# A change to a kernel

A Trainium2 kernel in raw Bass. Each change is traced through the code before it is run; then its result is given, and at the end why.

## The inputs

From the reference program:

~~~python
kernel_name = 'mk_adaln_d1_jaxref_r8_61d2ea'
~~~

The reference program's inputs, by name, type and shape:

~~~text
L0_attn_x: float32 [4, 512, 128]
L0_attn_Wd_q_w: float32 [128, 64]
L0_attn_Wd_q_b: float32 [64]
L0_attn_Wu_q_w: float32 [64, 128]
L0_attn_Wu_q_b: float32 [128]
L0_attn_Wq_r_w: float32 [64, 128]
L0_attn_Wq_r_b: float32 [128]
L0_attn_Wk_r_w: float32 [128, 128]
L0_attn_Wk_r_b: float32 [128]
L0_attn_Wd_kv_w: float32 [128, 64]
L0_attn_Wd_kv_b: float32 [64]
L0_attn_Wu_k_w: float32 [64, 128]
L0_attn_Wu_k_b: float32 [128]
L0_attn_Wu_v_w: float32 [64, 128]
L0_attn_Wu_v_b: float32 [128]
L0_attn_Wo_w: float32 [128, 128]
L0_attn_Wo_b: float32 [128]
L0_ffn_Wg: float32 [128, 8]
L0_ffn_W1: float32 [8, 128, 512]
L0_ffn_b1: float32 [8, 512]
L0_ffn_W2: float32 [8, 512, 128]
L0_ffn_b2: float32 [8, 128]
L0_c: float32 [4, 128]
L0_wmod: float32 [128, 768]
~~~

## The kernel

This version passes the check below. Parts that the changes do not touch are left out, as marked.

~~~python
import numpy as np
import concourse.bass as bass
from concourse import mybir
from contextlib import ExitStack
NB, L, D = 4, 512, 128
NT = NB * L
NH, HD = 16, 8
DC = 64
TC = L // 128
NS = NB * NH // 4
NE, FF, CAP = 8, 512, 2
TOP = NT * CAP // NE
FC = FF // 128
SC = TOP // 128
SCALE = 1.0 / 12.0
# ... lines 16 to 21 stand in the diff
EXACT = 10
EXP_BANKS = [(4, 5)[n] if n < 2 else (4, 5, 7)[(n + 1) % 3] for n in range(2 * 2 * TC)]
TURN_BANKS, LAST_TURN = (0, 2), 2
A_BANKS = (0, 3)
CHUNKS, SLOT_BANK = ((0, 2), (2, NE)), (2, 6)
M_GA, M_SB, M_CB, M_GB = range(4)
def build(nc, t, out):
# ... lines 29 to 32 left out
    ds = bass.ds
    qs_dram = nc.dram_tensor("q_parts", [NB, len(PART_Q), 2, HD, 8, L], bf16, kind="Internal").ap()
    ks_dram = nc.dram_tensor("k_parts", [NB, len(PART_Q), 2, HD, 8, L], bf16, kind="Internal").ap()
    rows_dram = nc.dram_tensor("rows", [NT, HW], fp32, kind="Internal").ap()
    ctx = ExitStack()
    with ctx:
        def sb(name, shape, dt=fp32):
            return ctx.enter_context(nc.sbuf_tensor(name, shape, dt))
        def sem(name):
            return ctx.enter_context(nc.semaphore(name))
# ... lines 43 to 50 stand in the diff
        cos_t = sb("cos_t", [D, L])
        sin_t = sb("sin_t", [D, L])
        wo = sb("wo", [D, D])
        wg = sb("wg", [D, NE])
        ident = sb("ident", [128, 128])
        se = sb("se", [D, 4, NB])
        modcol = sb("modcol", [D, 4, NB])
        modrow = sb("modrow", [128, NB, 4 * D])
        wo_g = sb("wo_g", [D, NB, D])
# ... lines 60 to 65 stand in the diff
        Vall = sb("Vall", [128, NB, 4, TC, 32])
        QB, KB = (sb(n, [128, 4, 2, L], bf16) for n in ("QB", "KB"))
# ... lines 68 to 70 left out
        big = sb("big", [128, 2 * 4 * TC * L])
        PT = big[:, :].rearrange("p (u j c q) -> p u j c q", u=2, j=4, c=TC)
        VA = sb("VA", [128, 2, TC, 4, 32])
# ... lines 74 to 76 left out
        def carve():
            at = [0]
            def view(*shape, dt=fp32):
                n = int(np.prod(shape)) * (4 if dt in (fp32, i32) else 2) // 4
                v = big[:, at[0]:at[0] + n]
                at[0] += n
                assert at[0] <= 2 * 4 * TC * L
                v = v if dt == fp32 else v.bitcast(dt)
                names = "abcd"[:len(shape)]
                return v.rearrange(f"p ({' '.join(names)}) -> p {' '.join(names)}", **dict(zip(names, shape)))
# ... lines 87 to 93 stand in the diff
        def flat(buf, letters):
            axes = " ".join(letters)
            return buf[:].rearrange(f"p {axes} -> p ({axes})")
        x2 = X
        aT = flat(QB, "abt")[:, 0:4 * L].bitcast(fp32).rearrange("p (u t) -> p u t", t=L)
        xn2 = flat(KB, "abt")[:, 0:4 * L].bitcast(fp32).rearrange("p (u c d) -> p u c d", u=2, c=TC)
# ... lines 100 to 102 left out
        sgn, mag = (rw_place[:, i * 2 * NB * D:(i + 1) * 2 * NB * D].rearrange("p (b j d) -> p b j d", b=NB, j=2)
# ... lines 104 to 108 left out
        view = carve()
# ... lines 110 to 123 left out
        view = carve()
# ... lines 125 to 129 left out
        iota32, tok16 = sb("iota32", [128, 32], fp16), sb("tok16", [128, NSEG], fp16)
        tok32, warm = sb("tok32", [128, NSEG]), sb("warm", [128, 1])
# ... lines 132 to 143 stand in the diff
        s_kad, s_kh, s_kr, s_km, s_kl = (sem(n) for n in ("s_kad", "s_kh", "s_kr", "s_km", "s_kl"))
        s_qh, s_qr, s_qm, s_ql = (sem(n) for n in ("s_qh", "s_qr", "s_qm", "s_ql"))
        w_k = [sem(f"w_k{u}") for u in range(2)]
        w_q = [sem(f"w_q{u}") for u in range(2)]
        s_one = sem("s_one")
        s_gate = sem("s_gate")
        l_g = [sem(f"l_g{r}") for r in range(4)]
        l_e = [sem(f"l_e{r}") for r in range(4)]
        s_mx, s_mxd, s_mt, s_mn, s_pp, s_parts = (
            sem(n) for n in ("s_mx", "s_mxd", "s_mt", "s_mn", "s_pp", "s_parts"))
        s_sc, s_ex, s_va, s_pv, s_oe, s_ot, s_rs, s_no = (
            sem(n) for n in ("s_sc", "s_ex", "s_va", "s_pv", "s_oe", "s_ot", "s_rs", "s_no"))
        s_prep, s_gp, s_xb = sem("s_prep"), sem("s_gp"), sem("s_xb")
        s_aT, s_aTe, s_y, s_x2 = (sem(n) for n in ("s_aT", "s_aTe", "s_y", "s_x2"))
        s_st2, s_v2, s_r2, s_xn2, s_xm2, s_h2 = (
            sem(n) for n in ("s_st2", "s_v2", "s_r2", "s_xn2", "s_xm2", "s_h2"))
        s_h2t, s_h2e, s_lg, s_gl, s_ge, s_g1, s_g = (
            sem(n) for n in ("s_h2t", "s_h2e", "s_lg", "s_gl", "s_ge", "s_g1", "s_g"))
        s_gr = sem("s_gr")
        w_out, w_row = sem("w_out"), sem("w_row")
        w_gb = sem("w_gb")
        l_top = sem("l_top")
        s_cnt, s_tot, s_cand, s_sig, s_sel, s_selp, s_tk = (
            sem(n) for n in ("s_cnt", "s_tot", "s_cand", "s_sig", "s_sel", "s_selp", "s_tk"))
        s_one_a, s_one_t = sem("s_one_a"), sem("s_one_t")
        s_tok = sem("s_tok")
        s_next, s_reach, s_found = sem("s_next"), sem("s_reach"), sem("s_found")
        s_one_ab, s_slot, s_idx, s_ones = sem("s_one_ab"), sem("s_slot"), sem("s_idx"), sem("s_ones")
        l_w1 = [sem(f"l_w1_{u}") for u in range(2)]
        l_w2 = [sem(f"l_w2_{u}") for u in range(2)]
        g_in = [sem(f"g_in{u}") for u in range(2)]
        w_sc = [sem(f"w_sc{u}") for u in range(2)]
        s_gt, s_gx, s_gg, s_up, s_gelu, s_dn, s_yb, s_yo = (
            sem(n) for n in ("s_gt", "s_gx", "s_gg", "s_up", "s_gelu", "s_dn", "s_yb", "s_yo"))
        block = ctx.enter_context(nc.Block())
        def max_bank(u, n):
            return 2 * ((u + n + (n >= TC)) % 2)
        @block.sync
# ... lines 182 to 215 stand in the diff
                        b = slice(q, q + 1) if isinstance(q, int) else ds(q, 1)
                        src = part[b, :, half, :, 2 * r:2 * r + 2, :]
                        rows = slice(64 * half, 64 * half + PR)
                        sp.dma_start(buf[rows, r], src.rearrange("o j d i t -> (o j) d (i t)")).then_inc(l_g[r], 16)
            def load_max(s, r):
                sp.wait_ge(s_parts, s + 1)
                for half in range(2):
                    for p in range(3):
                        at = 64 * half + PR + p
                        sp.dma_start(QB[at:at + 1, r].rearrange("p i q -> p (i q)"),
                                     mxp[8 * half:8 * half + 8, r % 2, p, :]).then_inc(l_e[r], 16)
            def step(q, r, more_group=True):
                s = q * 4 + r
                if more_group:
                    sp.wait_ge(s_sc, 16 * s)
                    load_group(q + (r + 3) // 4, (r + 3) % 4)
                load_max(s + 1, (r + 1) % 4)
            store_parts(0, 0)
            sp.wait_ge(s_one, 1)
# ... lines 235 to 242 stand in the diff
            load_max(0, 0)
            load_group(0, 3)
            for u in range(2):
                sp.wait_ge(w_k[u], 16 + 96)
                sp.wait_ge(w_q[u], 16 + 96)
            step(0, 0, more_group=False)
# ... lines 249 to 256 left out
            sp.wait_ge(s_gate, 2)
            for b in range(NB):
                sp.dma_start(
                    rows_dram[b * L:(b + 1) * L, D + NE:HW].rearrange("(c p) d -> p c d", p=128),
                    modrow[:, b:b + 1, M_GB * D:(M_GB + 1) * D].to_broadcast([128, TC, D])).then_inc(w_gb, 16)
            for b in range(NB):
                sp.wait_ge(s_x2, b + 1)
                sp.dma_start(out[b].rearrange("(c p) d -> p c d", p=128),
                             x2[:, b * TC:(b + 1) * TC, :]).then_inc(w_out, 16)
            sp.wait_ge(s_gr, NB)
            sp.wait_ge(s_h2, NB)
            sp.dma_start(rows_dram[:, 0:D + NE].rearrange("(n p) d -> p n d", p=128), rw[:]).then_inc(w_row, 16)
            def load_expert(e, u):
                if isinstance(e, int):
                    a, b = t["w1"][e], t["w2"][e]
                else:
                    a = t["w1"][ds(e, 1)].rearrange("o h f -> (o h) f")
                    b = t["w2"][ds(e, 1)].rearrange("o f h -> (o f) h")
                    sp.wait_ge(s_up, (e - 1) * FC)
                sp.dma_start(w1s[:, u, :], a).then_inc(l_w1[u], 16)
                if not isinstance(e, int):
                    sp.wait_ge(s_dn, (e - 1) * 2)
                sp.dma_start(w2s[:, u, :, :], b.rearrange("(c p) h -> p c h", p=128)).then_inc(l_w2[u], 16)
            load_expert(0, 0)
            load_expert(1, 1)
            with sp.Fori(1, NE // 2) as it:
                for u in range(2):
                    load_expert(it * 2 + u, u)
        @block.gpsimd
        def _(pool):
            for s_ in (s_kt, s_qt, s_kf, s_u, s_qad, s_qf):
                pool.sem_inc(s_, 1)
# ... lines 289 to 304 stand in the diff
            def parts_q(b, u, more=True):
                pool.wait_ge(s_qad, b + 2)
                pool.wait_ge(s_u, b + 2)
                nc.gpsimd.tensor_tensor(qf[:], qad[:], qu[:], ALU.add).then_inc(s_qf, 1)
                pool.wait_ge(s_qf, b + 2)
                pool.wait_ge(s_qh, b + 1)
                nc.gpsimd.tensor_tensor(qr[:], qf[:], qp[:, u, 0, :], ALU.subtract).then_inc(s_qr, 1)
                if more:
                    rotate_q(b + 1)
                pool.wait_ge(s_qm, b + 1)
                nc.gpsimd.tensor_tensor(qp[:, u, 2, :], qr[:], qp[:, u, 1, :], ALU.subtract).then_inc(s_ql, 1)
            rotate_q(0)
            with pool.Fori(0, NB // 2 - 1) as it:
                parts_q(it * 2, 0)
                parts_q(it * 2 + 1, 1)
            parts_q(NB - 2, 0)
            parts_q(NB - 1, 1, more=False)
            pool.wait_ge(s_prep, 2)
            def values(s, u):
# ... lines 324 to 333 stand in the diff
                pool.wait_ge(s_mn, s + 1)
                pool.sem_inc(s_held, 1)
                nc.gpsimd.tensor_copy(mxp[:, u, 0, :], mxn[:]).then_inc(s_pp, 1)
                pool.wait_ge(s_pp, 3 * s + 1)
                nc.gpsimd.tensor_tensor(mxr[:], mxn[:], mxp[:, u, 0, :], ALU.subtract).then_inc(s_pp, 1)
                pool.wait_ge(s_pp, 3 * s + 2)
                pool.sem_inc(s_held, 1)
                nc.gpsimd.tensor_copy(mxp[:, u, 1, :], mxr[:]).then_inc(s_pp, 1)
# ... lines 342 to 357 stand in the diff
                max_parts(it * 2 + 2, 0)
            values(14, 0)
            max_parts(15, 1)
            def rstd_2(b):
                t4 = slice(b * TC, (b + 1) * TC)
                pool.wait_ge(s_v2, b + 1)
                nc.gpsimd.tensor_tensor(rstd2[:, t4], var2[:, t4], mhalf[:, 0:TC], ALU.pow).then_inc(s_r2, 1)
            def rows_2(b):
                pool.wait_ge(s_xn2, b + 1)
                rows = rw[:, b * TC:(b + 1) * TC, 0:D]
                scale, shift = (modrow[:, b:b + 1, m * D:(m + 1) * D].to_broadcast([128, TC, D]) for m in (M_CB, M_SB))
                nc.gpsimd.tensor_tensor(rows, xn2[:, b % 2], scale, ALU.mult).then_inc(s_xm2, 1)
                pool.wait_ge(s_xm2, b + 1)
                nc.gpsimd.tensor_tensor(rows, rows, shift, ALU.add).then_inc(s_h2, 1)
# ... lines 372 to 394 left out
            def scatter(e):
                if e > 0:
                    pool.wait_ge(w_sc[(e - 1) % 2], (e - 1) // 2 * 64 + 64)
                for c in range(SC):
                    if c % (SC // 2) == 0:
                        pool.wait_ge(s_yo, 2 * e + c // (SC // 2) + 1)
                    pool.indirect_dma_start(
                        out=out_rows, out_offset=bass.IndirectOffsetOnAxis(ap=idx[:, e, c:c + 1], axis=0),
                        in_=ys[:, e % 2, c, :], in_offset=None, compute_op=ALU.add).then_inc(w_sc[e % 2], 16)
# ... lines 404 to 420 left out
        def _(act):
            act.wait_ge(l_c, 32)
# ... lines 423 to 463 stand in the diff
                    act.wait_ge(s_parts, s)
                nc.scalar.activation(mxn[:], ps[0:16, 7, 0:128], ACT.Copy).then_inc(s_mn, 1)
            def out_copy(s):
                act.wait_ge(s_pv, s + 1)
                if not (isinstance(s, int) and s == 0):
                    act.wait_ge(s_ot, s)
                nc.scalar.activation(osb[:], ps[:, 6, :], ACT.Copy).then_inc(s_oe, 1)
            def gates_out(b):
                act.wait_ge(s_gl, b + 1)
                cols = slice(b * TC * NE, (b + 1) * TC * NE)
                nc.scalar.activation(ge[:, cols], ps[:, 1, cols], ACT.Exp, scale=-1.0).then_inc(s_ge, 1)
            def step(s, u, prev=True, more_max=True, last=False):
                for n in range(16):
# ... lines 477 to 485 left out
                    if n == 0 and not (isinstance(s, int) and s < 2):
                        act.wait_ge(s_pv, s - 1)
                    act.wait_ge(s_sc, 16 * s + n + 1)
# ... lines 489 to 494 stand in the diff
            with act.Fori(1, NS // 2 - 1) as it:
                step(it * 2, 0)
                step(it * 2 + 1, 1)
            step(14, 0)
            step(15, 1, more_max=False, last=True)
# ... lines 500 to 502 left out
            nc.scalar.activation(tok32[:], tok16[:], ACT.Copy).then_inc(s_tok, 1)
            act.wait_ge(s_ones, 1)
            nc.scalar.activation(warm[:], ones[:, 0:1], ACT.Gelu)
            for n, (first, last) in enumerate(CHUNKS):
# ... lines 507 to 515 left out
                nc.scalar.activation(slots[0:16, cols], ps[0:16, SLOT_BANK[n], cols], ACT.Copy).then_inc(s_slot, 1)
            act.wait_ge(l_top, 16 * 8)
            def gelu(e, u):
                if not (isinstance(e, int) and e < 2):
                    act.wait_ge(s_dn, (e - 1) * 2)
                for f in range(FC):
                    act.wait_ge(s_up, e * FC + f + 1)
                    bias = b1c[:, e, f:f + 1] if isinstance(e, int) else b1c[:, ds(e, 1), f]
                    nc.scalar.activation(hid[:, u, f, :], ps[:, 1 + f, :], ACT.Gelu, bias=bias).then_inc(s_gelu, 1)
# ... lines 525 to 530 left out
        def _(dve):
            dve.wait_ge(s_silu, 1)
            nc.vector.tensor_scalar_add(se[:, 1, :], se[:, 0, :], 1.0).then_inc(s_silu, 1)
            dve.wait_ge(s_silu, 2)
            nc.vector.reciprocal(se[:, 2, :], se[:, 1, :]).then_inc(s_silu, 1)
            dve.wait_ge(s_silu, 3)
            nc.vector.tensor_tensor(se[:, 3, :], se[:, 2, :], cT[:], ALU.mult).then_inc(s_silu, 1)
            def moments(b):
                t4 = slice(b * TC, (b + 1) * TC)
                dve.wait_ge(l_x[b], 16)
                for n in range(b * TC, (b + 1) * TC):
                    ins = nc.vector.bn_stats(stat[:, n, :], X[:, n, :])
                ins.then_inc(s_stat, 1)
                dve.wait_ge(s_stat, 2 * b + 1)
                for n in range(b * TC, (b + 1) * TC):
# ... lines 546 to 558 stand in the diff
            nc.vector.tensor_copy(modcol[:, 0:4:2, :], cols[:, 0:4:2, :]).then_inc(s_modc, 1)
# ... lines 560 to 598 stand in the diff
                                               op0=ALU.add, op1=ALU.mult)
                nc.vector.scalar_tensor_tensor(out=kss[:], in0=ps[:, 3, :], scalar=bcol[:, 6:7], in1=sin_t[:],
                                               op0=ALU.add, op1=ALU.mult).then_inc(s_kt, 1)
            def parts_k(b, u, more=True):
                dve.wait_ge(s_kt, b + 2)
                nc.vector.tensor_tensor(kad[:], kcs[:], kss[:], ALU.add).then_inc(s_kad, 1)
                dve.wait_ge(s_kad, b + 1)
                dve.wait_ge(s_kc, b + 1)
                nc.vector.scalar_tensor_tensor(out=kf[:], in0=ps[:, 5, :], scalar=bcol[:, 4:5], in1=kad[:],
                                               op0=ALU.add, op1=ALU.add).then_inc(s_kf, 1)
                dve.wait_ge(s_qAB, b + 1)
# ... lines 610 to 612 left out
                nc.vector.scalar_tensor_tensor(out=qss[:], in0=ps[:, 7, :], scalar=bcol[:, 3:4], in1=sin_t[:],
                                               op0=ALU.add, op1=ALU.mult).then_inc(s_qt, 1)
# ... lines 615 to 617 left out
                dve.wait_ge(s_kh, b + 1)
                nc.vector.tensor_tensor(kr[:], kf[:], kp[:, u, 0, :], ALU.subtract).then_inc(s_kr, 1)
# ... lines 620 to 623 left out
                dve.wait_ge(s_km, b + 1)
                nc.vector.tensor_tensor(kp[:, u, 2, :], kr[:], kp[:, u, 1, :], ALU.subtract).then_inc(s_kl, 1)
            def normed(s, bank):
# ... lines 627 to 630 left out
                dst = (An[:, s // 4, :, s % 4, :] if isinstance(s, int) else
# ... lines 632 to 644 left out
            def step(s, u, prev=True, more_max=True):
# ... lines 646 to 650 left out
            def residual(b):
                t4 = range(b * TC, (b + 1) * TC)
# ... lines 653 to 833 left out
            def gated(e, u):
                b2v = b2r[:, e:e + 1, :] if isinstance(e, int) else b2r[:, ds(e, 1), :]
                for h in range(2):
                    tiles = slice(h * SC // 2, (h + 1) * SC // 2)
                    dve.wait_ge(s_dn, e * 2 + h + 1)
                    nc.vector.tensor_tensor(yb[:, u, tiles], ps[:, 5 + h, 0:TOP // 2].rearrange("p (c d) -> p c d", d=D),
                                            b2v.to_broadcast([128, SC // 2, D]), ALU.add).then_inc(s_yb, 1)
# ... lines 841 to 845 left out
                    nc.vector.tensor_tensor(ys[:, u, tiles], yb[:, u, tiles], gg[:, u, tiles],
                                            ALU.mult).then_inc(s_yo, 1)
# ... lines 848 to 860 left out
        def _(pe):
            mm = nc.tensor.matmul
            pe.wait_ge(s_silu, 4)
# ... lines 864 to 922 stand in the diff
                if n == 0:
                    pe.wait_ge(l_g[r], (q + 1) * 64)
                if n == TC + 1:
                    if not (isinstance(s, int) and s < 4):
                        pe.wait_ge(s_no, s - 3)
                elif not (isinstance(s, int) and 8 * s + n < 2):
# ... lines 929 to 934 left out
            def max_turn(s, u):
# ... lines 936 to 938 left out
                nc.tensor.transpose(ps[0:16, 7, 0:128], mx[:, u, :], ident[:]).then_inc(s_mt, 1)
            def exp_unit(q, r, n):
# ... lines 941 to 944 left out
                if n == 4:
                    pe.wait_ge(s_mn, min(s + 2, NS) if isinstance(s, int) else s + 2)
# ... lines 947 to 1019 left out
            def beside_14(n):
                for at, stage, b in ((0, turn_a, 0), (1, turn_a, 1), (2, project, 0), (3, turn_a, 2),
                                     (4, project, 1), (6, project, 2)):
                    if n == at:
                        stage(b)
            warm_x = ones[:].bitcast(bf16)
            def stay_warm(n):
                for _ in range(n):
                    mm(ps[:, 6, 0:256], warm_x[:, 0:128], warm_x, start=True, stop=True)
            def step(q, r, prev=True, prev2=True, more_max=True, turn=True, beside=None):
                s, u = q * 4 + r, r % 2
                for n in range(8):
                    if n == 1 and turn:
                        max_turn(s + 1, 1 - u)
                    if n == 4 and prev2:
# ... lines 1035 to 1037 left out
                    exp_unit(q, r, 2 * n)
                    exp_unit(q, r, 2 * n + 1)
                    if prev:
# ... lines 1041 to 1056 stand in the diff
            step(0, 2)
            step(0, 3)
            with pe.Fori(1, NB - 1) as q:
                for r in range(4):
                    step(q, r)
            step(3, 0)
# ... lines 1063 to 1069 stand in the diff
                    out_turn(13, LAST_TURN)
                if n == 6:
# ... lines 1072 to 1090 left out
            nc.tensor.transpose(ps[:, 3, 0:128], g_en[:].rearrange("p e n -> p (e n)"), ident[:]).then_inc(s_lg, 1)
            pe.wait_ge(l_top, 16 * 8)
            with pe.Fori(0, ROUNDS // 5) as it:
                for v in range(5):
                    pe.wait_ge(s_cnt, it * 5 + v + 1)
# ... lines 1096 to 1136 left out
            def down(e, u):
                pe.wait_ge(s_gelu, e * FC + FC)
                pe.wait_ge(l_w2[u], (e // 2 + 1) * 16)
                for c in range(SC):
                    h, at = c // (SC // 2), c % (SC // 2)
# ... lines 1142 to 1172 left out
def kernel(**inputs):
# ... lines 1174 to 1176 left out
    order = np.array([(8 * half + h8) * HD + d for half in range(2) for d in range(HD) for h8 in range(8)])
    swapped = order ^ 1
    vorder = np.array([(8 * half + 2 * g + i) * HD + d
                       for g in range(4) for i in range(2) for half in range(2) for d in range(HD)])
    none = np.zeros((DC, D), np.float32)
    cos, sin = tables()
    part = np.arange(128)
    seg = part // (128 // NE)
    arrays = {
# ... lines 1186 to 1192 stand in the diff
        "bcol": np.stack([np.concatenate([a["Wd_q_b"], a["Wd_kv_b"]]), a["Wu_q_b"][order], a["Wq_r_b"][order],
                          a["Wq_r_b"][swapped], a["Wu_k_b"][order], a["Wk_r_b"][order], a["Wk_r_b"][swapped]], 1),
        "brow": np.stack([a["Wu_v_b"][vorder], a["Wo_b"]]),
        "cos": cos[order], "sin": sin[order],
        "wo": a["Wo_w"][vorder, :],
# ... lines 1198 to 1203 left out
        "scale_t": np.tile(2.0 ** (2 * np.arange(ROUNDS - 1, -1, -1)), (128, 1)).astype(np.float32),
        "cand_t": np.tile(np.append(np.array([1, 2, 3, 0]) * 4 ** np.arange(ROUNDS - 1, -1, -1)[:, None], [[0] * 4], 0),
                          (128, 1, 1)).astype(np.int32),
        "iota32": np.tile(np.arange(32), (128, 1)).astype(np.float16),
# ... lines 1208 to 1217 left out
~~~

## The check

Each version is built for the chip and then run in the instruction-level simulator with its race detector on. The run must end, and the outputs must be finite and agree with the reference within bounds. A version can fail by a data race, a semaphore race, a deadlock, NaN or inf, wrong values, a read of memory that it has not written, or a refusal by the build. The simulator fills memory that was never written with NaN and refuses most reads of bytes that still belong to an earlier tile.

## Change 1, to the kernel above

~~~diff
--- before.py
+++ after.py
@@ -16,6 +16,7 @@
 EPS = 1e-5
 PART_Q = [0, 0, 0, 1, 1, 2]
 PART_K = [1, 0, 2, 0, 1, 0]
+ONE_PAIR = float(np.uint32(0x3F803F80).view(np.float32))
 PR = 8 * len(PART_Q)
 HW = D + NE + D
 ROUNDS = 15
@@ -43,8 +44,10 @@
         X = sb("X", [128, NB * TC, D])
         cT = sb("cT", [D, NB])
         wmod = sb("wmod", [D, 6 * D])
-        w_x = sb("w_x", [D, 3 * D])
+        w_x = sb("w_x", [D, 2 * D])
         w_ct = sb("w_ct", [128, 5 * D])
+        wdT = sb("wdT", [128, D])
+        wc = sb("wc", [D, 5 * D])
         bcol = sb("bcol", [D, 7])
         bv_row = sb("bv_row", [128, D])
         bo_row = sb("bo_row", [128, D])
@@ -60,6 +63,7 @@
         bo_g = sb("bo_g", [128, NB, D])
         stat = sb("stat", [128, NB * TC, 6])
         mv = sb("mv", [128, NB * TC, 2])
+        negm, nmr = sb("negm", [128, NB * TC]), sb("nmr", [128, NB * TC])
         var = sb("var", [128, NB * TC])
         rstd = sb("rstd", [128, NB * TC])
         mhalf = sb("mhalf", [128, NB * TC])
@@ -87,7 +91,7 @@
             return view
         view = carve()
         xn = view(NB * TC, D)
-        hT, ct = view(NB, L), view(NB, L)
+        hT = view(NB, L)
         kcs, kss, kad, kf, kr = (view(L) for _ in range(5))
         qcs, qss, qad, qu, qf, qr = (view(L) for _ in range(6))
         kp, qp = view(2, 3, L, dt=bf16), view(2, 3, L, dt=bf16)
@@ -132,12 +136,13 @@
         ones = sb("ones", [128, 128])
         ps = ctx.enter_context(nc.psum_tensor("ps", [128, 8, 512], fp32))
         l_x = [sem(f"l_x{b}") for b in range(NB)]
-        l_id, l_w, l_tab, l_c = sem("l_id"), sem("l_w"), sem("l_tab"), sem("l_c")
+        l_id, l_w, l_wx, l_tab, l_o, l_c = (sem(n) for n in ("l_id", "l_w", "l_wx", "l_tab", "l_o", "l_c"))
         s_silu, s_mod, s_modc, s_modr = sem("s_silu"), sem("s_mod"), sem("s_modc"), sem("s_modr")
         s_stat, s_ln = sem("s_stat"), sem("s_ln")
         s_const = sem("s_const")
         s_rstd, s_xn = sem("s_rstd"), sem("s_xn")
-        s_T, s_hT, s_CT, s_ct, s_V, s_vd = (sem(n) for n in ("s_T", "s_hT", "s_CT", "s_ct", "s_V", "s_vd"))
+        s_T, s_hT, s_V, s_vd = (sem(n) for n in ("s_T", "s_hT", "s_V", "s_vd"))
+        s_nm, s_wc, s_wce, s_bias, s_bd = (sem(n) for n in ("s_nm", "s_wc", "s_wce", "s_bias", "s_bd"))
         s_held = sem("s_held")
         s_kt, s_qt, s_kf, s_u, s_qad, s_qf = (sem(n) for n in ("s_kt", "s_qt", "s_kf", "s_u", "s_qad", "s_qf"))
         s_kAB, s_qAB, s_qc, s_kc = (sem(n) for n in ("s_kAB", "s_qAB", "s_qc", "s_kc"))
@@ -182,34 +187,39 @@
         def _(sp):
             sp.dma_start(cT[:], t["cT"]).then_inc(l_c, 16)
             sp.dma_start(wmod[:], t["wmod"]).then_inc(l_c, 16)
-            sp.dma_start(ident[:], t["ident"]).then_inc(l_id, 16)
-            for b in range(NB):
+            def load_x(b):
                 sp.dma_start(X[:, b * TC:(b + 1) * TC, :],
                              t["x"][b].rearrange("(c p) d -> p c d", p=128)).then_inc(l_x[b], 16)
-                if b < 3:
-                    dst, src = ((w_x, "w_x"), (bcol, "bcol"), (w_ct, "w_ct"))[b]
-                    sp.dma_start(dst[:], t[src]).then_inc(l_w, 16)
+            load_x(0)
+            sp.dma_start(wdT[:], t["wdT"]).then_inc(l_w, 16)
+            sp.dma_start(w_ct[:], t["w_ct"]).then_inc(l_w, 16)
+            sp.dma_start(bcol[:], t["bcol"]).then_inc(l_w, 16)
+            load_x(1)
+            sp.dma_start(ident[:], t["ident"]).then_inc(l_id, 16)
+            sp.dma_start(w_x[:], t["w_x"]).then_inc(l_wx, 16)
+            load_x(2)
+            load_x(3)
             sp.dma_start(cos_t[:], t["cos"]).then_inc(l_tab, 16)
             sp.dma_start(sin_t[:], t["sin"]).then_inc(l_tab, 16)
             sp.dma_start(bv_row[:], t["brow"][0:1, :].to_broadcast([128, D])).then_inc(l_tab, 16)
-            sp.dma_start(bo_row[:], t["brow"][1:2, :].to_broadcast([128, D])).then_inc(l_tab, 16)
-            sp.dma_start(wo[:], t["wo"]).then_inc(l_tab, 16)
-            sp.dma_start(wg[:], t["wg"]).then_inc(l_tab, 16)
+            sp.dma_start(bo_row[:], t["brow"][1:2, :].to_broadcast([128, D])).then_inc(l_o, 16)
+            sp.dma_start(wo[:], t["wo"]).then_inc(l_o, 16)
+            sp.dma_start(wg[:], t["wg"]).then_inc(l_o, 16)
             for dst, src in ((b1c, "b1c"), (same_e, "same_e"), (lower, "lower"), (scale_t, "scale_t"), (cand_t, "cand_t"),
                              (iota32, "iota32"), (tok16, "tok16")):
                 sp.dma_start(dst[:], t[src]).then_inc(l_top, 16)
             sp.dma_start(b2r[:], t["b2"].unsqueeze(0).to_broadcast([128, NE, D])).then_inc(l_top, 16)
             def store_parts(b, u):
-                for buf, dram, order, done, w in ((kp, ks_dram, PART_K, s_kl, w_k),
-                                                  (qp, qs_dram, PART_Q, s_ql, w_q)):
+                for buf, dram, order, p, done, w in ((kp, ks_dram, PART_K, 0, s_kh, w_k), (kp, ks_dram, PART_K, 1, s_km, w_k),
+                                                     (qp, qs_dram, PART_Q, 0, s_qh, w_q), (kp, ks_dram, PART_K, 2, s_kl, w_k),
+                                                     (qp, qs_dram, PART_Q, 1, s_qm, w_q), (qp, qs_dram, PART_Q, 2, s_ql, w_q)):
                     sp.wait_ge(done, b + 1)
                     places = dram[b].rearrange("j a d h t -> (a d h) j t")
-                    for p in range(3):
-                        at = [j for j in range(len(order)) if order[j] == p]
-                        step = at[1] - at[0] if len(at) > 1 else 1
-                        sp.dma_start(
-                            places[:, at[0]:at[-1] + 1:step, :],
-                            buf[:, u, p, :].unsqueeze(1).to_broadcast([128, len(at), L])).then_inc(w[u], 16)
+                    at = [j for j in range(len(order)) if order[j] == p]
+                    step = at[1] - at[0] if len(at) > 1 else 1
+                    sp.dma_start(
+                        places[:, at[0]:at[-1] + 1:step, :],
+                        buf[:, u, p, :].unsqueeze(1).to_broadcast([128, len(at), L])).then_inc(w[u], 16)
             def load_group(q, r):
                 for buf, part in ((KB, ks_dram), (QB, qs_dram)):
                     for half in range(2):
@@ -235,8 +245,8 @@
             sp.wait_ge(w_k[0], 16 + 48)
             sp.wait_ge(w_q[0], 16 + 48)
             load_group(0, 0)
+            load_group(0, 1)
             store_parts(1, 1)
-            load_group(0, 1)
             store_parts(2, 0)
             load_group(0, 2)
             store_parts(3, 1)
@@ -289,16 +299,18 @@
             for s_ in (*w_k, *w_q):
                 pool.sem_inc(s_, 16)
             nc.gpsimd.memset(mhalf[:], -0.5).then_inc(s_const, 1)
+            nc.gpsimd.memset(KB[:].rearrange("p r i t -> p (r i t)").bitcast(fp32), ONE_PAIR).then_inc(s_one, 1)
+            nc.gpsimd.memset(VA[:], 0.0).then_inc(s_prep, 1)
+            pool.wait_ge(s_prep, 1)
+            nc.gpsimd.memset(VA[:, :, :, :, HD:HD + 1], 1.0).then_inc(s_prep, 1)
+            nc.gpsimd.memset(ones[:], 1.0).then_inc(s_ones, 1)
             pool.wait_ge(s_const, 1)
             for b in range(NB):
                 t4 = slice(b * TC, (b + 1) * TC)
                 pool.wait_ge(s_ln, b + 1)
                 nc.gpsimd.tensor_tensor(rstd[:, t4], var[:, t4], mhalf[:, t4], ALU.pow).then_inc(s_rstd, 1)
-            nc.gpsimd.memset(KB[:], 1.0).then_inc(s_one, 1)
-            nc.gpsimd.memset(VA[:], 0.0).then_inc(s_prep, 1)
-            pool.wait_ge(s_prep, 1)
-            nc.gpsimd.memset(VA[:, :, :, :, HD:HD + 1], 1.0).then_inc(s_prep, 1)
-            nc.gpsimd.memset(ones[:], 1.0).then_inc(s_ones, 1)
+                pool.wait_ge(s_rstd, b + 1)
+                nc.gpsimd.tensor_tensor(nmr[:, t4], negm[:, t4], rstd[:, t4], ALU.mult).then_inc(s_nm, 1)
             def rotate_q(b):
                 pool.wait_ge(s_qt, b + 2)
                 nc.gpsimd.tensor_tensor(qad[:], qcs[:], qss[:], ALU.add).then_inc(s_qad, 1)
@@ -324,10 +336,16 @@
                 if not (isinstance(s, int) and s < 2):
                     pool.wait_ge(s_pv, s - 1)
                 pool.sem_inc(s_held, 1)
-                src = (Vall[:, s // 4, s % 4] if isinstance(s, int)
-                       else Vall[:, ds(s // 4, 1), ds(s % 4, 1)].rearrange("p a b c d -> p (a b c) d"))
-                nc.gpsimd.tensor_copy(VA[:, u, :, :, 0:HD],
-                                      src.rearrange("p c (j d) -> p c j d", d=HD)).then_inc(s_va, 1)
+                g4 = bv_row[:].rearrange("p (g w) -> p g w", g=4)
+                if isinstance(s, int):
+                    pool.wait_ge(s_vd, s // 4 + 1)
+                    src, bias = Vall[:, s // 4, s % 4], g4[:, s % 4:s % 4 + 1]
+                else:
+                    src = Vall[:, ds(s // 4, 1), ds(s % 4, 1)].rearrange("p a b c d -> p (a b c) d")
+                    bias = g4[:, ds(s % 4, 1)]
+                nc.gpsimd.tensor_tensor(VA[:, u, :, :, 0:HD], src.rearrange("p c (j d) -> p c j d", d=HD),
+                                        bias.rearrange("p o (j d) -> p o j d", d=HD).to_broadcast([128, TC, 4, HD]),
+                                        ALU.add).then_inc(s_va, 1)
             def max_parts(s, u):
                 if not (isinstance(s, int) and s < 2):
                     pool.wait_ge(s_sc, 16 * (s - 2) + 1)
@@ -342,16 +360,51 @@
                 pool.wait_ge(s_pp, 3 * s + 3)
                 nc.gpsimd.tensor_tensor(mxp[:, u, 2, :], mxr[:], mxp[:, u, 1, :],
                                         ALU.subtract).then_inc(s_parts, 1)
+            gate_rows = modrow[:, :, :].rearrange("p b (j c) -> p b j c", c=D)[:, :, 0:4:3, :]
+            ga, cb = (modrow[:, :, m * D:(m + 1) * D] for m in (M_GA, M_CB))
+            def gates_size(n):
+                b2 = slice(2 * n, 2 * n + 2)
+                v, sgn_n, mag_n = gate_rows[:, b2], sgn[:, b2], mag[:, b2]
+                pool.wait_ge(s_modr, 2 * n + 2)
+                nc.gpsimd.tensor_scalar(sgn_n, v, 0.0, 0.5, ALU.is_ge, ALU.subtract).then_inc(s_gp, 1)
+                pool.wait_ge(s_gp, 4 * n + 1)
+                nc.gpsimd.tensor_tensor(mag_n, v, sgn_n, ALU.mult).then_inc(s_gp, 1)
+            def gates_bound(n):
+                b2 = slice(2 * n, 2 * n + 2)
+                v, sgn_n, mag_n = gate_rows[:, b2], sgn[:, b2], mag[:, b2]
+                pool.wait_ge(s_gp, 4 * n + 2)
+                nc.gpsimd.tensor_scalar(mag_n, mag_n, 0.125, 4.0, ALU.max, ALU.mult).then_inc(s_gp, 1)
+                pool.wait_ge(s_gp, 4 * n + 3)
+                nc.gpsimd.tensor_tensor(v, mag_n, sgn_n, ALU.mult).then_inc(s_gp, 1)
+            def gates_use(n):
+                b2 = slice(2 * n, 2 * n + 2)
+                nc.gpsimd.tensor_scalar(cb[:, b2], cb[:, b2], 1.0, None, ALU.add)
+                pool.wait_ge(s_gp, 4 * n + 4)
+                pool.wait_ge(l_o, 48)
+                nc.gpsimd.tensor_tensor(wo_g[:, b2], ga[:, b2], wo[:].unsqueeze(1).to_broadcast([D, 2, D]), ALU.mult)
+                nc.gpsimd.tensor_tensor(bo_g[:, b2], ga[:, b2], bo_row[:].unsqueeze(1).to_broadcast([128, 2, D]),
+                                        ALU.mult).then_inc(s_gate, 1)
+            pool.wait_ge(s_bd, 1)
             max_parts(0, 0)
             values(0, 0)
             max_parts(1, 1)
+            gates_size(0)
+            gates_bound(0)
             values(1, 1)
             max_parts(2, 0)
+            gates_use(0)
+            gates_size(1)
+            values(2, 0)
+            max_parts(3, 1)
+            gates_bound(1)
+            gates_use(1)
+            values(3, 1)
+            max_parts(4, 0)
             pool.wait_ge(s_gate, 2)
             xv = X[:, :, :].rearrange("p (b c) d -> p b c d", b=NB)
             nc.gpsimd.tensor_tensor(xv, xv, bo_g[:].unsqueeze(2).to_broadcast([128, NB, TC, D]),
                                     ALU.add).then_inc(s_xb, 1)
-            with pool.Fori(1, NS // 2 - 1) as it:
+            with pool.Fori(2, NS // 2 - 1) as it:
                 values(it * 2, 0)
                 max_parts(it * 2 + 1, 1)
                 values(it * 2 + 1, 1)
@@ -423,41 +476,63 @@
             nc.scalar.activation(se[:, 0, :], cT[:], ACT.Exp, scale=-1.0).then_inc(s_silu, 1)
             def modrow_out(b):
                 act.wait_ge(s_mod, b + 2)
-                nc.scalar.activation(modrow[:, b, :], ps[:, 2 + b % 2, :], ACT.Copy).then_inc(s_modr, 1)
-            modrow_out(0)
-            modrow_out(1)
-            act.wait_ge(s_modc, 2)
+                nc.scalar.activation(modrow[:, b, :], ps[:, (1, 6, 6, 6)[b], :], ACT.Copy).then_inc(s_modr, 1)
+            def normed_1(b):
+                act.wait_ge(s_nm, b + 1)
+                for n in range(b * TC, (b + 1) * TC):
+                    ins = nc.scalar.activation(xn[:, n, :], X[:, n, :], ACT.Identity, bias=nmr[:, n:n + 1],
+                                               scale=rstd[:, n:n + 1])
+                ins.then_inc(s_xn, 1)
             def h_out(b):
                 act.wait_ge(s_T, b + 1)
-                nc.scalar.activation(hT[:, b, :], ps[:, 6 + b % 2, :], ACT.Identity,
+                nc.scalar.activation(hT[:, b, :], ps[:, b % 2, :], ACT.Identity,
                                      bias=modcol[:, 0, b:b + 1], scale=modcol[:, 1, b:b + 1]).then_inc(s_hT, 1)
-            def ct_out(b):
-                act.wait_ge(s_CT, b + 1)
-                nc.scalar.activation(ct[:, b, :], ps[:, b % 2, :], ACT.Identity, bias=bcol[:, 0:1]).then_inc(s_ct, 1)
+            def values_out(b):
+                act.wait_ge(s_V, b + 1)
+                nc.scalar.activation(Vall[:, b], ps[:, 4 + b % 2, :].rearrange("p (c g d) -> p g c d", c=TC, g=4),
+                                     ACT.Copy).then_inc(s_vd, 1)
+            def key_high(b, u):
+                act.wait_ge(s_kf, b + 2)
+                act.wait_ge(w_k[u], b // 2 * 48 + 16)
+                nc.scalar.activation(kp[:, u, 0, :], kf[:], ACT.Copy).then_inc(s_kh, 1)
+            def query_straight(b):
+                act.wait_ge(s_qc, b + 1)
+                act.wait_ge(s_qf, b + 1)
+                nc.scalar.activation(qu[:], ps[:, 4, :], ACT.Identity, bias=bcol[:, 1:2]).then_inc(s_u, 1)
+            def key_mid(b, u):
+                act.wait_ge(s_kr, b + 1)
+                nc.scalar.activation(kp[:, u, 1, :], kr[:], ACT.Copy).then_inc(s_km, 1)
+            def query_high(b, u):
+                act.wait_ge(s_qf, b + 2)
+                act.wait_ge(w_q[u], b // 2 * 48 + 16)
+                nc.scalar.activation(qp[:, u, 0, :], qf[:], ACT.Copy).then_inc(s_qh, 1)
+            def query_mid(b, u):
+                act.wait_ge(s_qr, b + 1)
+                nc.scalar.activation(qp[:, u, 1, :], qr[:], ACT.Copy).then_inc(s_qm, 1)
+            act.wait_ge(s_wc, 1)
+            nc.scalar.activation(wc[:, 0:512], ps[:, 6, :], ACT.Copy)
+            nc.scalar.activation(wc[:, 512:640], ps[:, 7, 0:128], ACT.Copy).then_inc(s_wce, 1)
+            act.wait_ge(s_modc, 2)
+            normed_1(0)
             h_out(0)
-            act.wait_ge(l_w, 48)
+            modrow_out(0)
             for b in range(1, NB):
+                normed_1(b)
                 h_out(b)
-                ct_out(b - 1)
-                if b >= 2:
-                    modrow_out(b)
-            ct_out(NB - 1)
-            with act.Fori(0, NB // 2) as it:
-                for u in range(2):
-                    b = it * 2 + u
-                    act.wait_ge(s_kf, b + 2)
-                    act.wait_ge(w_k[u], it * 48 + 16)
-                    nc.scalar.activation(kp[:, u, 0, :], kf[:], ACT.Copy).then_inc(s_kh, 1)
-                    act.wait_ge(s_qc, b + 1)
-                    act.wait_ge(s_qf, b + 1)
-                    nc.scalar.activation(qu[:], ps[:, 4, :], ACT.Identity, bias=bcol[:, 1:2]).then_inc(s_u, 1)
-                    act.wait_ge(s_kr, b + 1)
-                    nc.scalar.activation(kp[:, u, 1, :], kr[:], ACT.Copy).then_inc(s_km, 1)
-                    act.wait_ge(s_qf, b + 2)
-                    act.wait_ge(w_q[u], it * 48 + 16)
-                    nc.scalar.activation(qp[:, u, 0, :], qf[:], ACT.Copy).then_inc(s_qh, 1)
-                    act.wait_ge(s_qr, b + 1)
-                    nc.scalar.activation(qp[:, u, 1, :], qr[:], ACT.Copy).then_inc(s_qm, 1)
+            act.wait_ge(s_bd, 1)
+            for b in range(NB):
+                u = b % 2
+                key_high(b, u)
+                query_straight(b)
+                if b:
+                    query_mid(b - 1, 1 - u)
+                key_mid(b, u)
+                query_high(b, u)
+            query_mid(NB - 1, 1)
+            modrow_out(1)
+            values_out(0)
+            values_out(1)
+            modrow_out(2)
             def max_out(s):
                 act.wait_ge(s_mt, s + 1)
                 if not (isinstance(s, int) and s == 0):
@@ -489,6 +564,9 @@
                     nc.scalar.activation(PT[:, u, 2 * i + half, kc, :], ps[:, EXP_BANKS[n], :], ACT.Exp,
                                          scale=SCALE).then_inc(s_ex, 1)
             max_out(0)
+            values_out(2)
+            values_out(3)
+            modrow_out(3)
             max_out(1)
             step(0, 0, prev=False, more_max=False)
             step(1, 1, prev=False)
@@ -546,13 +624,8 @@
                     ins = nc.vector.bn_aggr(mv[:, n, :], stat[:, n, :])
                 ins.then_inc(s_stat, 1)
                 dve.wait_ge(s_stat, 2 * b + 2)
+                nc.vector.tensor_scalar(negm[:, t4], mv[:, t4, 0], -1.0, None, ALU.mult)
                 nc.vector.tensor_scalar_add(var[:, t4], mv[:, t4, 1], EPS).then_inc(s_ln, 1)
-            def norm(b):
-                dve.wait_ge(s_rstd, b + 1)
-                for n in range(b * TC, (b + 1) * TC):
-                    ins = nc.vector.tensor_scalar(xn[:, n, :], X[:, n, :], mv[:, n, 0:1], rstd[:, n:n + 1],
-                                                  ALU.subtract, ALU.mult)
-                ins.then_inc(s_xn, 1)
             moments(0)
             dve.wait_ge(s_mod, 1)
             cols = ps[:, 4, 0:4 * NB].rearrange("p (j b) -> p j b", b=NB)
@@ -560,39 +633,12 @@
             nc.vector.tensor_scalar_add(modcol[:, 1:4:2, :], cols[:, 1:4:2, :], 1.0).then_inc(s_modc, 1)
             for b in range(1, NB):
                 moments(b)
-                norm(b - 1)
-            norm(NB - 1)
-            gate_rows = modrow[:, :, :].rearrange("p b (j c) -> p b j c", c=D)[:, :, 0:4:3, :]
-            ga, cb = (modrow[:, :, m * D:(m + 1) * D] for m in (M_GA, M_CB))
-            def gates_prep(n):
-                b2 = slice(2 * n, 2 * n + 2)
-                v, sgn_n, mag_n = gate_rows[:, b2], sgn[:, b2], mag[:, b2]
-                dve.wait_ge(s_modr, 2 * n + 2)
-                nc.vector.tensor_scalar(sgn_n, v, 0.0, 0.5, ALU.is_ge, ALU.subtract).then_inc(s_gp, 1)
-                dve.wait_ge(s_gp, 4 * n + 1)
-                nc.vector.tensor_tensor(mag_n, v, sgn_n, ALU.mult).then_inc(s_gp, 1)
-                dve.wait_ge(s_gp, 4 * n + 2)
-                nc.vector.scalar_tensor_tensor(out=mag_n, in0=mag_n, scalar=0.125, in1=sgn_n, op0=ALU.max,
-                                               op1=ALU.mult).then_inc(s_gp, 1)
-                nc.vector.tensor_scalar(cb[:, b2], cb[:, b2], 1.0, None, ALU.add)
-                dve.wait_ge(s_gp, 4 * n + 3)
-                nc.vector.tensor_scalar(v, mag_n, 4.0, None, ALU.mult).then_inc(s_gp, 1)
-                dve.wait_ge(s_gp, 4 * n + 4)
-                nc.vector.tensor_tensor(wo_g[:, b2], ga[:, b2], wo[:].unsqueeze(1).to_broadcast([D, 2, D]), ALU.mult)
-                nc.vector.tensor_tensor(bo_g[:, b2], ga[:, b2], bo_row[:].unsqueeze(1).to_broadcast([128, 2, D]),
-                                        ALU.mult).then_inc(s_gate, 1)
-            def values_out(b):
-                dve.wait_ge(s_V, b + 1)
-                nc.vector.tensor_tensor(
-                    Vall[:, b], ps[:, 4 + b % 2, :].rearrange("p (c g d) -> p g c d", c=TC, g=4),
-                    bv_row[:].rearrange("p (g d) -> p g d", g=4).unsqueeze(2).to_broadcast([128, 4, TC, 32]),
-                    ALU.add).then_inc(s_vd, 1)
-            dve.wait_ge(l_tab, 96)
-            gates_prep(0)
-            for b in range(NB):
-                values_out(b)
-            gates_prep(1)
+            dve.wait_ge(s_bias, 1)
             dve.wait_ge(l_w, 48)
+            dve.wait_ge(l_tab, 48)
+            nc.vector.tensor_tensor(bcol[:, 1:5], bcol[:, 1:5], ps[:, 5, 0:4], ALU.add)
+            nc.vector.tensor_tensor(bv_row[:], bv_row[:], ps[:, 5, 128:256], ALU.add).then_inc(s_bd, 1)
+            dve.wait_ge(s_bd, 1)
             def rotate_k(b):
                 dve.wait_ge(s_kAB, b + 1)
                 nc.vector.scalar_tensor_tensor(out=kcs[:], in0=ps[:, 2, :], scalar=bcol[:, 5:6], in1=cos_t[:],
@@ -864,59 +910,67 @@
             for j, m in enumerate((0, 1, 3, 4)):
                 ins = mm(ps[:, 4, j * NB:(j + 1) * NB], wmod[:, m * D:(m + 1) * D], se[:, 3, :], start=True, stop=True)
             ins.then_inc(s_mod, 1)
-            def modrows(b):
-                if b >= 2:
-                    pe.wait_ge(s_modr, b - 1)
-                mm(ps[:, 2 + b % 2, :], se[:, 3, b:b + 1].to_broadcast([D, 128]), wmod[:, 2 * D:6 * D],
+            pe.wait_ge(l_w, 48)
+            mm(ps[:, 6, :], wdT[:], w_ct[:, 0:512], start=True, stop=True)
+            mm(ps[:, 7, 0:D], wdT[:], w_ct[:, 512:640], start=True, stop=True).then_inc(s_wc, 1)
+            for j in range(4):
+                mm(ps[:, 5, j:j + 1], w_ct[:, j * D:(j + 1) * D], bcol[:, 0:1], start=True, stop=True)
+            mm(ps[:, 5, 128:256], bcol[:, 0:1].to_broadcast([128, 128]), w_ct[:, 4 * D:5 * D],
+               start=True, stop=True).then_inc(s_bias, 1)
+            def modrows(b, bank):
+                mm(ps[:, bank, :], se[:, 3, b:b + 1].to_broadcast([D, 128]), wmod[:, 2 * D:6 * D],
                    start=True, stop=True).then_inc(s_mod, 1)
-            modrows(0)
-            modrows(1)
+            def turn_x(b):
+                pe.wait_ge(s_xn, b + 1)
+                if b == 2:
+                    pe.wait_ge(s_hT, 1)
+                if b == 1:
+                    pe.wait_ge(s_modr, 1)
+                if b == 3:
+                    pe.wait_ge(s_hT, 2)
+                for c in range(TC):
+                    ins = nc.tensor.transpose(ps[:, b % 2, c * 128:(c + 1) * 128], xn[:, b * TC + c, :], ident[:])
+                ins.then_inc(s_T, 1)
+            def project_k(b):
+                pe.wait_ge(s_hT, b + 1)
+                pe.wait_ge(s_kt, b + 1)
+                mm(ps[:, 2, :], w_x[:, 0:D], hT[:, b, :], start=True, stop=True)
+                mm(ps[:, 3, :], w_x[:, D:2 * D], hT[:, b, :], start=True, stop=True).then_inc(s_kAB, 1)
+            def project_rest(b):
+                pe.wait_ge(s_kf, b + 1)
+                mm(ps[:, 5, :], wc[:, 3 * D:4 * D], hT[:, b, :], start=True, stop=True).then_inc(s_kc, 1)
+                pe.wait_ge(s_qt, b + 1)
+                mm(ps[:, 6, :], wc[:, D:2 * D], hT[:, b, :], start=True, stop=True)
+                mm(ps[:, 7, :], wc[:, 2 * D:3 * D], hT[:, b, :], start=True, stop=True).then_inc(s_qAB, 1)
+                pe.wait_ge(s_u, b + 1)
+                mm(ps[:, 4, :], wc[:, 0:D], hT[:, b, :], start=True, stop=True).then_inc(s_qc, 1)
+            def project_v(b):
+                if b < 2:
+                    pe.wait_ge((s_u, s_kf)[b], NB + 1)
+                else:
+                    pe.wait_ge(s_vd, b - 1)
+                for c in range(TC):
+                    ins = mm(ps[:, 4 + b % 2, c * 128:(c + 1) * 128], hT[:, b, c * 128:(c + 1) * 128],
+                             wc[:, 4 * D:5 * D], start=True, stop=True)
+                ins.then_inc(s_V, 1)
             pe.wait_ge(l_id, 16)
+            turn_x(0)
+            modrows(0, 1)
+            pe.wait_ge(l_wx, 16)
+            project_k(0)
+            turn_x(1)
+            pe.wait_ge(s_wce, 1)
             pe.wait_ge(s_modc, 2)
-            for n in range(NB + 2):
-                if n < NB:
-                    b = n
-                    pe.wait_ge(s_xn, b + 1)
-                    if b >= 2:
-                        pe.wait_ge(s_hT, b - 1)
-                    for c in range(TC):
-                        ins = nc.tensor.transpose(ps[:, 6 + b % 2, c * 128:(c + 1) * 128], xn[:, b * TC + c, :],
-                                                  ident[:])
-                    ins.then_inc(s_T, 1)
-                if 1 <= n <= NB:
-                    b = n - 1
-                    pe.wait_ge(s_hT, b + 1)
-                    if b == 0:
-                        pe.wait_ge(l_w, 48)
-                    if b >= 2:
-                        pe.wait_ge(s_ct, b - 1)
-                    mm(ps[:, b % 2, :], w_x[:, 0:D], hT[:, b, :], start=True, stop=True).then_inc(s_CT, 1)
-                if n >= 2:
-                    b = n - 2
-                    pe.wait_ge(s_ct, b + 1)
-                    if b >= 2:
-                        pe.wait_ge(s_vd, b - 1)
-                    for c in range(TC):
-                        ins = mm(ps[:, 4 + b % 2, c * 128:(c + 1) * 128], ct[64:128, b, c * 128:(c + 1) * 128],
-                                 w_ct[64:128, 4 * D:5 * D], start=True, stop=True)
-                    ins.then_inc(s_V, 1)
-                if 2 <= n < NB:
-                    modrows(n)
-            pe.wait_ge(s_modr, NB)
-            with pe.Fori(0, NB) as b:
-                h_b = hT[:, ds(b, 1), :].rearrange("p o t -> p (o t)")
-                c_b = ct[:, ds(b, 1), :].rearrange("p o t -> p (o t)")
-                pe.wait_ge(s_kt, b + 1)
-                mm(ps[:, 2, :], w_x[:, D:2 * D], h_b, start=True, stop=True)
-                mm(ps[:, 3, :], w_x[:, 2 * D:3 * D], h_b, start=True, stop=True).then_inc(s_kAB, 1)
-                pe.wait_ge(s_vd, NB)
-                pe.wait_ge(s_kf, b + 1)
-                mm(ps[:, 5, :], w_ct[:, 3 * D:4 * D], c_b, start=True, stop=True).then_inc(s_kc, 1)
-                pe.wait_ge(s_qt, b + 1)
-                mm(ps[:, 6, :], w_ct[:, D:2 * D], c_b, start=True, stop=True)
-                mm(ps[:, 7, :], w_ct[:, 2 * D:3 * D], c_b, start=True, stop=True).then_inc(s_qAB, 1)
-                pe.wait_ge(s_u, b + 1)
-                mm(ps[:, 4, :], w_ct[:, 0:D], c_b, start=True, stop=True).then_inc(s_qc, 1)
+            pe.wait_ge(s_bd, 1)
+            project_rest(0)
+            turn_x(2)
+            project_k(1)
+            turn_x(3)
+            project_rest(1)
+            project_k(2)
+            project_rest(2)
+            project_k(3)
+            project_rest(3)
             def max_unit(q, r, n):
                 s, u = q * 4 + r, r % 2
                 i, qc = n // 4, n % 4
@@ -1041,16 +1095,36 @@
                         weigh(s - 1, 1 - u, n // 2, slice(n % 2 * (L // 2), (n % 2 + 1) * (L // 2)))
                     if beside is not None:
                         beside(n)
-            pe.wait_ge(s_kt, NB + 1)
+            pe.wait_ge(s_hT, NB)
             for n in range(8):
+                if n == 1:
+                    pe.wait_ge(s_kt, NB + 1)
                 max_unit(0, 0, n)
+                if n == 2:
+                    pe.wait_ge(s_qt, NB + 1)
+                    modrows(1, 6)
+                if n == 4:
+                    project_v(0)
+                if n == 6:
+                    project_v(1)
+                if n == 7:
+                    pe.wait_ge(s_modr, 2)
+                    modrows(2, 6)
             for done in (s_kf, s_u, s_qt):
                 pe.wait_ge(done, NB + 1)
             max_turn(0, 0)
             pe.wait_ge(s_ones, 1)
             for n in range(8):
                 max_unit(0, 1, n)
-                stay_warm(4)
+                if n == 1:
+                    project_v(2)
+                elif n == 3:
+                    project_v(3)
+                elif n == 5:
+                    pe.wait_ge(s_modr, 3)
+                    modrows(3, 6)
+            pe.wait_ge(s_vd, NB)
+            pe.wait_ge(s_modr, NB)
             max_turn(1, 1)
             step(0, 0, prev=False, prev2=False, turn=False, beside=lambda n: stay_warm(4))
             step(0, 1, prev2=False)
@@ -1063,7 +1137,7 @@
             step(3, 1)
             pe.wait_ge(s_mxd, 8 * NS)
             pe.wait_ge(s_gate, 2)
-            pe.wait_ge(l_tab, 96)
+            pe.wait_ge(l_o, 48)
             step(3, 2, more_max=False, beside=beside_14)
             for n in range(8):
                 if n == 4:
@@ -1186,7 +1260,8 @@
         "x": a["x"],
         "cT": a["c"].T,
         "wmod": a["wmod"],
-        "w_x": np.concatenate([a["Wd_q_w"], a["Wd_kv_w"], a["Wk_r_w"][:, order], a["Wk_r_w"][:, swapped]], 1),
+        "wdT": np.concatenate([a["Wd_q_w"].T, a["Wd_kv_w"].T], 0),
+        "w_x": np.concatenate([a["Wk_r_w"][:, order], a["Wk_r_w"][:, swapped]], 1),
         "w_ct": np.concatenate([
             np.concatenate([a["Wu_q_w"][:, order], a["Wq_r_w"][:, order], a["Wq_r_w"][:, swapped], none, none], 1),
             np.concatenate([none, none, none, a["Wu_k_w"][:, order], a["Wu_v_w"][:, vorder]], 1)], 0),
~~~

### Trace

1. Hunks, in order.
   - ONE_PAIR constant.
   - `w_x` shrinks to 2D; `wdT`, `wc`, `negm`, `nmr` are new.
   - `ct` leaves the carve of `big`, so later views move down.
   - Semaphores: `l_wx`, `l_o`, `s_nm`, `s_wc`, `s_wce`, `s_bias`, `s_bd` in; `s_CT`, `s_ct` out.
   - SP: load order; `l_tab` becomes 48, `l_o` 48; `store_parts` goes part by part; `load_group(0, 1)` moves up.
   - Pool: memsets earlier, `nmr`, biased `values`, gates taken from DVE, Fori starts at 2.
   - ACT: normalisation, wc copy, values copy, static q/k loop.
   - DVE: `negm`, bias folding; norm, gates and values removed.
   - PE: folded weights, static projections, `project_v` and `modrows` beside the max units.
   - Host arrays `wdT`, `w_x`.

2. Is the folded algebra right? `mm(ps[:, 6, :], wdT[:], w_ct[:, 0:512])` gives wdT.T @ w_ct. wdT rows 0-63 are Wd_q.T and 64-127 Wd_kv.T; w_ct has zeros in the opposite halves, so wc = Wd·Wu in each column block. Column blocks 0..4 are q, q-rot, q-rot swapped, k, v, and `project_rest`/`project_v` use them so. The bias matmuls give four columns for `bcol[:, 1:5]`, matching Wu_q, Wq_r, swapped, Wu_k, and 128 identical rows for `bv_row`. K is 128, fp32 into PSUM, each output within one bank. Five start=True matmuls share bank 5, but none accumulates later, and the Trainium skill (PSUM) says the start flag clears bits, not data. Values agree.

3. Are the folded biases read too early? DVE waits `s_bias`, `l_w` 48, `l_tab` 48, writes both, and increments `s_bd` on the second; its queue is FIFO. ACT, Pool, PE and DVE each wait `s_bd` 1 before the first use. PE reads only `bcol[:, 0:1]`, which DVE does not write. Closed.

4. Normalisation: `negm` precedes `var ... then_inc(s_ln, 1)` on DVE. Pool waits `s_ln`, writes rstd, waits `s_rstd, b + 1`, writes nmr, increments `s_nm`. ACT computes X·rstd − mean·rstd with two [128,1] operands, legal for ACTIVATE. X landed through `l_x`, `s_ln`, `s_nm`.

5. Startup banks. Bank 1 takes `modrows(0, 1)` and then `turn_x(1)`, which waits `s_modr` 1. Bank 0 is reused by `turn_x(2)` after `s_hT` 1, bank 1 by `turn_x(3)` after `s_hT` 2. Banks 6 and 7 (wc) are released by `s_wce`, bank 5 by `s_bd`, bank 4 (cols) by `s_modc` 2, all waited before `project_rest(0)`. No collision.

6. Is there a cycle PE/ACT/DVE/Pool?
   - ACT must pass h_out(3), needing s_T 4, before query work. PE reaches turn_x(3) after rest(0), which needs only the initial 1 in `s_kf`, `s_qt`, `s_u`, and project_k(1), which needs s_hT 2 and s_kt 2 from rotate_k(0). It gets there.
   - rest(1) then waits s_u 2, given by query_straight(0).
   - ACT now delays query_mid(b−1) until after key_high(b) and query_straight(b). For b=1: key_high(1) needs s_kf 3, from parts_k(1), after key_mid(0), already issued. query_straight(1) needs s_qc 2 and s_qf 2; qf(0) needs only s_u 2. Then query_mid(0) needs s_qr 1, from s_qh 1, already given.
   - Pool runs rotate_q(1) before waiting s_qm 1: it needs s_qt 3, from DVE after rest(1), which needs nothing from query_mid(0).
   - At b=3 the trailing `query_mid(NB - 1, 1)` lets Pool finish s_ql 4. No cycle in the printed lines.

7. Stores: each call adds 48 to w_k[u] and 48 to w_q[u]. key_high(2) waits 1·48+16 = 64, all k stores of batch 0; query_high(2) likewise. Parts 1 and 2 are rewritten only after s_kh/s_qh of that batch. SP's order kh, km, qh, kl, qm, ql has no inverse dependency. `load_group(0, 1)` reads batch 0, complete at w 64, and follows that wait. Closed.

8. The KB memset covers the same bytes as 32-bit words 0x3F803F80, two bf16 ones; SP waits `s_one` before loading. VA keeps its s_prep wait, and `ones` its s_ones.

9. Does the shifted carve meet PT? xn 0-2048, hT 2048-4096, k temporaries to 6656, q temporaries to 9728, kp to 11264, qp to 12800 words; PT u=0 is 0-8192. So qcs, qss, qad are now under u=0. Exp of step 0 needs load_max(0,0), issued after `store_parts(3, 1)` saw s_kl and s_ql 4, so all temporaries are consumed. kp/qp lie under u=1 only; step 1 needs load_max(1,1), which SP issues after w_k and w_q reach 16+96. hT is last read by project_v(3), and PE waits `s_vd, NB` before step(0,0). Ordered.

10. Late projections. PE waits `s_hT, NB`, so bank 0 is free; `s_kt, NB + 1` before n=1 frees bank 2. modrows(1,6) waits s_qt 5: bank 6 was drained. project_v(0) waits s_u 5 (bank 4), project_v(1) s_kf 5 (bank 5); v(2), v(3) wait s_vd 1, 2. modrows(2,6), (3,6) wait s_modr 2, 3.
    ACT order is modrow 1, values 0, values 1, modrow 2, max_out(0), values 2, values 3, modrow 3, max_out(1). PE issues modrows 1, v0, v1, modrows 2, max_turn(0), v2, v3, modrows 3, max_turn(1). The orders match, so neither stalls for ever. PE then waits s_vd 4 and s_modr 4 before stay_warm and exp touch banks 4-6.

11. Do the dynamic `values` lack an s_vd wait? They begin at s=4. Before that Pool waited s_modr 4 in gates_size(1), incremented after values_out(3) on ACT, a FIFO queue. So Vall for all batches is ready. Slices are [128,4,4,8] for src, bias and VA alike. Fori(2,7) covers values 4..13 and max_parts 5..14; values 0-3 and max_parts 0-4 are unrolled, values 14 and 15 and max_parts 15 follow. Complete.

12. Gates on Pool: max(|v|/2, .125)·4·sgn equals the old product. Chained steps wait s_gp 1..4, then 5..8; `s_gate` reaches 2. The operands are all SBUF, so the Pool's lack of PSUM access is respected. `wo`, `bo_row` are covered by l_o 48. X is rewritten after s_gate 2, hence after normed_1(3) on ACT. The placement of sgn/mag (`rw_place`) is left out, so their longer lifetime cannot be checked.

13. Space grows by about 2.7 KiB per partition; the total cannot be formed from the printed lines. Remaining waits on `l_tab` and `l_o` use 48, matching three loads each.

14. No printed line yields a fault. The riskiest new access is exp writing PT over hT and the q temporaries, closed by `pe.wait_ge(s_vd, NB)` and by load_max(0,0) following store_parts(3,1). Residual doubt lies in the hidden place of sgn/mag. The forecast is a pass.

Verdict before the run: it passes the check (chance of passing: 80 in 100).

### Result

The version passed the check. It also gave the right result on a Trainium2 chip.

## Why change 1 passed

A near version failed with a data race:

~~~text
PsumBankConflict: PSUM bank conflict (core 0): Activation READ(ps) and the earlier PE WRITE(ps) both use PSUM bank 7, partitions 0-31, and nothing orders them: the earlier instruction is PE instruction #83 and engine Activation is only synchronized with PE instructions through #79.
Prior Instruction I-2447 :  PE Matmult out=[dt.float32@ps_set+3840:[[4096, 128], [1, 256]]] in=[dt.bfloat16@ones_set:[[256, 128], [1, 256]], dt.bfloat16@ones_set:[[256, 128], [1, 128]]] start_tensor_calc=True stop_tensor_calc=True tile_size=(128, 128) tile_position=(0, 0) 
[cut]
~~~

From that version to this one:

~~~diff
--- before.py
+++ after.py
@@ -1080,5 +1080,5 @@
             def stay_warm(n):
                 for _ in range(n):
-                    mm(ps[:, 7, 256:512], warm_x[:, 0:128], warm_x, start=True, stop=True)
+                    mm(ps[:, 6, 0:256], warm_x[:, 0:128], warm_x, start=True, stop=True)
             def step(q, r, prev=True, prev2=True, more_max=True, turn=True, beside=None):
                 s, u = q * 4 + r, r % 2
@@ -1124,6 +1124,4 @@
                     pe.wait_ge(s_modr, 3)
                     modrows(3, 6)
-                else:
-                    stay_warm(2)
             pe.wait_ge(s_vd, NB)
             pe.wait_ge(s_modr, NB)
~~~

The easiest place to break was `stay_warm`, whose dummy matmuls must use a bank that nobody is reading. Bank 7 is unsafe there: `max_turn` puts its transpose in `ps[0:16, 7, 0:128]`, and, of PE's semaphores, `max_out` on ACT waits only for `s_mt` before reading it.

The near version's `stay_warm` wrote `ps[:, 7, 256:512]`. The message's offset 3840 is 7·512 + 256, with bf16 `ones` as both inputs, so the writer, PE #83, is a `stay_warm` matmul. ACT knew PE only through #79. The ACT reader is likely `max_out(0)`, and the writer likely one of the `stay_warm(2)` calls in the removed `else`. Different columns do not help: message and Trainium skill (PSUM) both count bank and quadrant. By that page it would collide on a chip if the two accesses overlap in time; not run.

Here the dummies go to `ps[:, 6, 0:256]`, and the call in the `max_unit(0, 1, n)` loop is gone. With the dummies in bank 6 that call could not stay as it was, since in that loop bank 6 carries `modrows(2, 6)` and `modrows(3, 6)` for ACT. The remaining printed call, `beside=lambda n: stay_warm(4)`, runs after `pe.wait_ge(s_modr, NB)`, when ACT has taken the last rows from bank 6.

The trace in hindsight. The forecast was right. Step 10 decided it: it matched the PE and ACT orders and closed bank 6 with s_modr 4 before `stay_warm`. It did not ask what would happen with bank 7 beside `max_out`, or why the loop lost its `stay_warm(4)`; step 14 named the PT overlay as riskiest.

Step 13 is false in "about 2.7 KiB": −512 + 512 + 2560 + 128 = 2688 bytes, 2.63 KiB. Step 6 is false in "qf(0) needs only s_u 2": `parts_q` also waits for `s_qad` 2, which Pool's earlier `rotate_q(0)` gives, so no cycle follows. The other numbers recount, among them the carve ends of step 9 and the store count 64 of step 7.

Step 9 rests on left-out exp lines for the `load_max` waits. Step 12 left the place of `sgn` and `mag` open. The pass and the correct chip run settle the space doubt and show no harm from that placement.

To carry over. When projections are moved beside max units in banks that warm-up matmuls also use, check each dummy write by bank and quadrant against every pending ACT read, whatever the columns. Find the PE wait that covers that read.
